# A change to a kernel

A Trainium2 kernel in raw Bass. Each change is traced through the code before it is run; then its result is given, and at the end why.

## The inputs

The reference program's inputs, by name, type and shape:

~~~text
L0_attn_u: float32 [8, 512, 128]
L0_attn_W_in: float32 [1064, 128]
L0_attn_conv_w: float32 [288, 1, 4]
L0_attn_conv_b: float32 [288]
L0_attn_dt_bias: float32 [8]
L0_attn_A_log: float32 [8]
L0_attn_D_param: float32 [8]
L0_attn_ln_gamma: float32 [256]
L0_attn_ln_beta: float32 [256]
L0_attn_W_gate: float32 [256, 256]
L0_attn_b_gate: float32 [256]
L0_attn_W_out: float32 [128, 512]
L0_ffn_shared_up: float32 [2, 64, 128]
L0_ffn_shared_down: float32 [2, 128, 64]
L0_ffn_routed_up: float32 [16, 64, 128]
L0_ffn_routed_down: float32 [16, 128, 64]
L0_ffn_router_w: float32 [16, 128]
L1_attn_Wq: float32 [128, 128]
L1_attn_bq: float32 [128]
L1_attn_Wk: float32 [128, 128]
L1_attn_bk: float32 [128]
L1_attn_Wv: float32 [128, 128]
L1_attn_bv: float32 [128]
L1_attn_Wo: float32 [128, 128]
L1_attn_bo: float32 [128]
L1_attn_g1: float32 [128]
L1_attn_b1: float32 [128]
L1_attn_W1: float32 [128, 512]
L1_attn_c1: float32 [512]
L1_attn_W2: float32 [512, 128]
L1_attn_c2: float32 [128]
L1_attn_g2: float32 [128]
L1_attn_b2: float32 [128]
L1_ffn_gate_w: float32 [8, 128]
L1_ffn_gate_b: float32 [8]
L1_ffn_w1: float32 [8, 512, 128]
L1_ffn_b1: float32 [8, 512]
L1_ffn_w2: float32 [8, 128, 512]
L1_ffn_b2: float32 [8, 128]
~~~

## The kernel

This version passes the check below. Parts that the changes do not touch are left out, as marked.

~~~python
from contextlib import ExitStack
import numpy as np
import concourse.bass as bass
from concourse import mybir
F32 = mybir.dt.float32
BF16 = mybir.dt.bfloat16
ALU = mybir.AluOpType
ACT = mybir.ActivationFunctionType
AXX = mybir.AxisListType.X
P = 128
BATCH, SEQ = 8, 512
TILES = SEQ // P
# ... lines 13 to 36 left out
def wait(eng, sem, value):
    if isinstance(value, int) and value <= 0:
        return
    eng.wait_ge(sem, value)
def live(n, c, lag):
    return not isinstance(n, int) or 0 <= n * TILES + c - lag < NT
# ... lines 43 to 48 left out
class Core:
# ... lines 50 to 54 left out
    def sem(self, name):
        return self.ctx.enter_context(self.nc.semaphore(name))
def norm_phase(nc, core, tag, x, x_loaded, w_small, n_small, n_exp, bias_row, logits, top8, xn_tokens):
    with ExitStack() as ctx:
        sb = lambda name, shape, dt=F32: ctx.enter_context(nc.sbuf_tensor(tag + name, shape, dt))
        sem = lambda name: ctx.enter_context(nc.semaphore(tag + name))
        stats = sb("stats", [P, TILES, 6])
        mean_var = sb("mean_var", [P, TILES, 2])
        var_eps = sb("var_eps", [P, TILES])
        rstd = sb("rstd", [P, TILES])
# ... lines 65 to 68 left out
        stats_done, mv_done, vareps_done, rstd_done = sem("stats_done"), sem("mv_done"), sem("vareps_done"), sem("rstd_done")
        xn_done, turned, xnT_done, small_mm, small_done, top_done = (
# ... lines 71 to 74 left out
        with nc.Block() as block:
            @block.vector
            def _(dve):
# ... lines 78 to 89 left out
                def normalise(n):
                    dve.wait_ge(rstd_done, n + 1)
                    for c in range(TILES):
                        t = n * TILES + c
                        wait(dve, turned, t - TILES + 1)
                        if xn_tokens is not None:
                            wait(dve, xnT_done, 3 * (t - TILES + 1))
                        nc.vector.tensor_scalar(xn[:, c, :], x[:, bass.ds(t * P, P)], mean_var[:, c, 0:1],
                                                rstd[:, c:c + 1], ALU.subtract, ALU.mult).then_inc(xn_done, 1)
# ... lines 99 to 165 left out
def routing0_phase(nc, core, logits, top8, dt_bias, a_log):
    with ExitStack() as ctx:
        sb = lambda name, shape, dt=F32: ctx.enter_context(nc.sbuf_tensor("r0_" + name, shape, dt))
        sem = lambda name: ctx.enter_context(nc.semaphore("r0_" + name))
# ... lines 170 to 182 left out
        dve_step, a_ready, act_ready, decay_ready, sums_ready, sums_copied = (
# ... lines 184 to 256 left out
def experts0_phase(nc, core, w_up, w_down):
    with ExitStack() as ctx:
        sb = lambda name, shape, dt=F32: ctx.enter_context(nc.sbuf_tensor("m0_" + name, shape, dt))
        sem = lambda name: ctx.enter_context(nc.semaphore("m0_" + name))
# ... lines 261 to 263 left out
        up_done, gelu_done, gates_in, spread_done, gated_done, down_done, added = (
# ... lines 265 to 270 left out
        with nc.Block() as block:
# ... lines 272 to 331 left out
            def _(dve):
                def add(n):
                    dve.wait_ge(down_done, (n + 1) * UPS)
                    here = core.x[:, bass.ds(n * SEQ, SEQ)]
# ... lines 336 to 347 left out
def skip_phase(nc, core, w_zx, w_out):
    with ExitStack() as ctx:
        sb = lambda name, shape, dt=F32: ctx.enter_context(nc.sbuf_tensor("sk_" + name, shape, dt))
        sem = lambda name: ctx.enter_context(nc.semaphore("sk_" + name))
        silu = sb("silu", [P, 2, SEQ])
        skip = sb("skip", [P, 2, SEQ])
        in_done, silu_done, skip_done, out_done, added = (
# ... lines 355 to 357 left out
        with nc.Block() as block:
# ... lines 359 to 390 left out
            def _(dve):
                def add(n):
                    dve.wait_ge(out_done, n + 1)
                    here = core.x[:, bass.ds(n * SEQ, SEQ)]
# ... lines 395 to 405 left out
def conv_phase(nc, core, w_xbc, conv_w, conv_b):
    with ExitStack() as ctx:
        sb = lambda name, shape, dt=F32: ctx.enter_context(nc.sbuf_tensor("cv_" + name, shape, dt))
        sem = lambda name: ctx.enter_context(nc.semaphore("cv_" + name))
# ... lines 410 to 415 left out
        pads_zero, in_done, first_tap, taps_done, silu_done, turned, kept = (
# ... lines 417 to 419 left out
        with nc.Block() as block:
            @block.tensor
            def _(pe):
                def project(n):
                    for m in range(3):
                        wait(pe, first_tap, 3 * (n - 1) + m + 1)
                        nc.tensor.matmul(ps_in[m][:, :], w_xbc[:, m * P:(m + 1) * P],
                                         core.xnT[:, bass.ds(n * SEQ, SEQ)], start=True, stop=True).then_inc(in_done, 1)
                def turn(n):
                    pe.wait_ge(silu_done, 3 * n + 3)
                    for c in range(TILES):
# ... lines 431 to 434 left out
                        nc.tensor.transpose(ps_turn[c % 2][:, INNER:INNER + NSTATE], b_act[:, c * P:(c + 1) * P],
                                            core.ident[0:NSTATE, 0:NSTATE]).then_inc(turned, 1)
# ... lines 437 to 443 left out
            def _(act):
                def sequence(n):
# ... lines 446 to 453 left out
                    wait(act, turned, TILES * n)
# ... lines 455 to 464 left out
            def _(dve):
# ... lines 466 to 468 left out
                def keep(n):
                    for c in range(TILES):
                        t = n * TILES + c
                        dve.wait_ge(turned, t + 1)
                        nc.vector.tensor_copy(core.x_tokens[:, bass.ds(t, 1), :].rearrange("p o c -> p (o c)"),
                                              ps_turn[c % 2][:, 0:INNER + NSTATE]).then_inc(kept, 1)
                def sequence(n):
                    for m in range(3):
                        r = ROWS[m]
                        dve.wait_ge(first_tap, 3 * n + m + 1)
                        for k in range(PAD):
                            if k:
                                dve.wait_ge(taps_done, 9 * n + 3 * m + k)
                            nc.vector.scalar_tensor_tensor(summed[0:r, m, :], padded[0:r, m, k:k + SEQ],
                                                           conv_w[0:r, TAPS * m + k:TAPS * m + k + 1], summed[0:r, m, :],
                                                           ALU.mult, ALU.add).then_inc(taps_done, 1)
# ... lines 485 to 488 left out
def ssm_phase(nc, core, w_gate, w_out, gamma, beta, b_gate, d_param):
    with ExitStack() as ctx:
        sb = lambda name, shape, dt=F32: ctx.enter_context(nc.sbuf_tensor("ss_" + name, shape, dt))
        sem = lambda name: ctx.enter_context(nc.semaphore("ss_" + name))
# ... lines 493 to 505 left out
        mean_var = sb("mean_var", [P, 2, 2])
        var_eps = sb("var_eps", [P, 2])
        rstd = sb("rstd", [P, 2])
# ... lines 509 to 516 left out
        s = type("Sems", (), {k: sem(k) for k in names.split()})
# ... lines 518 to 521 left out
        HALF = HEADS // 2
# ... lines 523 to 535 left out
        with nc.Block() as block:
            @block.gpsimd
            def _(pool):
                def prepare(n, c):
# ... lines 540 to 553 left out
                    nc.gpsimd.tensor_tensor(x_dt[:, b, :].rearrange("p (h d) -> p h d", h=HEADS), x_t,
                                            heads(of_tile(core.dt)), ALU.mult).then_inc(s.local_ready, 1)
                    nc.gpsimd.tensor_tensor(x_end[:, b, :].rearrange("p (h d) -> p h d", h=HEADS), x_t,
                                            heads(of_tile(core.w_end)), ALU.mult).then_inc(s.local_ready, 1)
                    nc.gpsimd.tensor_tensor(x_d[:, b, :].rearrange("p (h d) -> p h d", h=HEADS), x_t,
                                            heads(d_param), ALU.mult).then_inc(s.local_ready, 1)
                def root(n, c):
                    t = tile(n, c)
                    b = c % 2
                    pool.wait_ge(s.mv_done, t + 1)
                    nc.gpsimd.tensor_tensor(var_eps[:, b:b + 1], mean_var[:, b, 1:2], core.eps[:, 0:1], ALU.add).then_inc(s.vareps_done, 1)
                    wait(pool, s.norm_done, t - 1)
                    pool.wait_ge(s.vareps_done, t + 1)
                    nc.gpsimd.tensor_tensor(rstd[:, b:b + 1], var_eps[:, b:b + 1], core.minus_half[:, 0:1], ALU.pow).then_inc(s.rstd_done, 1)
                def steps(n):
                    for c in range(TILES):
                        if live(n, c, 0):
                            prepare(n, c)
                        if live(n, c, ROOT):
                            root(*back(n, c, ROOT))
                sequences(pool, steps)
            @block.tensor
            def _(pe):
# ... lines 577 to 605 left out
                def turn(n, c):
                    t = tile(n, c)
                    pe.wait_ge(s.norm_done, t + 1)
# ... lines 609 to 611 left out
                    last.then_inc(s.turned, 1)
                def gate(n):
                    pe.wait_ge(s.yT_done, 2 * TILES * (n + 1))
                    pe.wait_ge(s.added, n + 1)
# ... lines 616 to 628 left out
                def steps(n):
                    for c in range(TILES):
                        if live(n, c, 0):
                            chunk(n, c)
                        if live(n, c, TURN):
                            turn(*back(n, c, TURN))
                        if live(n, c, OUTPUTS):
                            outputs(*back(n, c, OUTPUTS))
                        if (m := sequence_due(n, c, GATE)) is not None:
                            gate(m)
                        if (m := sequence_due(n, c, OUT)) is not None:
                            out(m)
# ... lines 641 to 644 left out
            def _(act):
                def exponentials(n, c):
                    t = tile(n, c)
                    for half in range(2):
                        act.wait_ge(s.diff_done, 2 * t + half + 1)
                        here = mix[:, c % 2, half * HALF:(half + 1) * HALF, :]
                        nc.scalar.activation(here, here, ACT.Exp).then_inc(s.exp_done, 1)
                def keep(n, c):
                    t = tile(n, c)
                    act.wait_ge(s.turned, t + 1)
# ... lines 655 to 665 left out
                def steps(n):
                    for c in range(TILES):
                        if live(n, c, 0):
                            exponentials(n, c)
                        if live(n, c, TURN):
                            keep(*back(n, c, TURN))
                        if (m := sequence_due(n, c, GATE)) is not None:
                            squash(m)
# ... lines 674 to 676 left out
            def _(dve):
                dve.sem_inc(s.added, 1)
                nc.vector.tensor_scalar(half_bias[:, :], b_gate, 0.5, None, ALU.mult).then_inc(s.halves_ready, 1)
                nc.vector.tensor_scalar(half_out[:, :], w_out[:, 2 * P:4 * P], 0.5, None, ALU.mult).then_inc(s.halves_ready, 1)
                def differences(n, c):
                    t = tile(n, c)
                    for half in range(2):
                        wait(dve, s.weights_done, 2 * (t - 2) + half + 1)
                        dve.wait_ge(s.spread_done, 2 * t + half + 1)
                        here = core.cum[:, bass.ds(t, 1), half * HALF:(half + 1) * HALF].rearrange("p o h -> p (o h)")
                        nc.vector.tensor_tensor(mix[:, c % 2, half * HALF:(half + 1) * HALF, :],
                                                ps_spread[half][:, :].rearrange("p (h t) -> p h t", h=HALF),
                                                here.unsqueeze(2).to_broadcast([P, HALF, P]), ALU.subtract).then_inc(s.diff_done, 1)
                    wait(dve, s.weights_done, 2 * (t - 1))
                    dve.wait_ge(s.bc_mm, t + 1)
                    nc.vector.tensor_tensor(bc[:, c % 2, :], ps_bc[:, 0:P], core.upper[:, :], ALU.mult).then_inc(s.bc_done, 1)
                def update_state(n, c):
# ... lines 694 to 699 left out
                    fade = core.exp_total[0:NSTATE, bass.ds(tile(n, c), 1), :].rearrange("p o h -> p (o h)")
                    nc.vector.tensor_tensor(new.rearrange("p (h d) -> p h d", h=HEADS), old.rearrange("p (h d) -> p h d", h=HEADS),
                                            fade.unsqueeze(2).to_broadcast([NSTATE, HEADS, HDIM]), ALU.mult).then_inc(s.scaled_done, 1)
                    dve.wait_ge(s.scaled_done, 2 * n + c)
                    nc.vector.tensor_tensor(new, ps_state[0:NSTATE, 0:INNER], new, ALU.add).then_inc(s.state_done, 1)
                def finish(n, c):
                    t = tile(n, c)
                    b = c % 2
                    here = y[:, b, :]
                    wait(dve, s.norm_done, t - 1)
                    dve.wait_ge(s.y_mm, t + 1)
                    dve.wait_ge(s.local_ready, COPIES * (t + 1))
                    if c:
                        fade = core.exp_cum[:, bass.ds(t, 1), :].rearrange("p o h -> p (o h)")
                        nc.vector.tensor_tensor(here.rearrange("p (h d) -> p h d", h=HEADS),
                                                ps_y[:, INNER:2 * INNER].rearrange("p (h d) -> p h d", h=HEADS),
                                                fade.unsqueeze(2).to_broadcast([P, HEADS, HDIM]), ALU.mult).then_inc(s.inter_done, 1)
                        dve.wait_ge(s.inter_done, 6 * n + 2 * c - 1)
                        nc.vector.tensor_tensor(here, here, x_d[:, c, :], ALU.add).then_inc(s.inter_done, 1)
                        dve.wait_ge(s.inter_done, 6 * n + 2 * c)
                        nc.vector.tensor_tensor(here, ps_y[:, 0:INNER], here, ALU.add).then_inc(s.y_free, 1)
                    else:
                        nc.vector.tensor_tensor(here, ps_y[:, 0:INNER], x_d[:, c, :], ALU.add).then_inc(s.y_free, 1)
                    dve.wait_ge(s.y_free, t + 1)
                    nc.vector.bn_stats(stats[:, b, :], here).then_inc(s.y_done, 1)
                    dve.wait_ge(s.y_done, t + 1)
                    nc.vector.memset(core.spare[:, 0:1], 0.0)
                    nc.vector.bn_aggr(mean_var[:, b, :], stats[:, b, :]).then_inc(s.mv_done, 1)
                def weigh(n, c):
# ... lines 729 to 731 left out
                    for half in range(2):
                        dve.wait_ge(s.exp_done, 2 * t + half + 1)
                        nc.vector.scalar_tensor_tensor(weights[:, c % 2, half * HALF:(half + 1) * HALF, :],
                                                       mix[:, c % 2, half * HALF:(half + 1) * HALF, :], 1.0,
                                                       bc[:, c % 2, :].unsqueeze(1).to_broadcast([P, HALF, P]),
                                                       ALU.min, ALU.mult).then_inc(s.weights_done, 1)
                def normalise(n, c):
                    t = tile(n, c)
                    b = c % 2
                    dve.wait_ge(s.rstd_done, t + 1)
                    wait(dve, s.turned, t - 1)
                    nc.vector.tensor_scalar(y_norm[:, b, :], y[:, b, :], mean_var[:, b, 0:1], rstd[:, b:b + 1],
                                            ALU.subtract, ALU.mult).then_inc(s.norm_done, 1)
                def apply_gate(n):
                    for m in range(2):
                        dve.wait_ge(s.tanh_done, 2 * n + m + 1)
                        nc.vector.scalar_tensor_tensor(tanh[:, m, :], tanh[:, m, :], 1.0, yT[:, m, :],
                                                       ALU.add, ALU.mult).then_inc(s.gated_done, 1)
                def add(n):
                    dve.wait_ge(s.out_done, n + 2)
                    here = core.x[:, bass.ds(n * SEQ, SEQ)]
                    nc.vector.tensor_tensor(here, ps_out[:, :], here, ALU.add).then_inc(s.added, 1)
                def steps(n):
                    for c in range(TILES):
                        if live(n, c, 0):
                            differences(n, c)
                            if c < TILES - 1:
                                update_state(n, c)
                        if live(n, c, NORMALISE):
                            normalise(*back(n, c, NORMALISE))
                        if live(n, c, WEIGH):
                            weigh(*back(n, c, WEIGH))
                        if live(n, c, FINISH):
                            finish(*back(n, c, FINISH))
                        if (m := sequence_due(n, c, GATE)) is not None:
                            apply_gate(m)
                        if (m := sequence_due(n, c, ADD)) is not None:
                            add(m)
                dve.wait_ge(s.halves_ready, 2)
                sequences(dve, steps)
def attention_phase(nc, core, wq, wk, wv, bq, bk, bv, head_mask, same_head, one_hot, key_mask):
    with ExitStack() as ctx:
        sb = lambda name, shape, dt=F32: ctx.enter_context(nc.sbuf_tensor("at_" + name, shape, dt))
        sem = lambda name: ctx.enter_context(nc.semaphore("at_" + name))
        STEPS = TILES * GROUPS
        BT = P // WIN
        RING = 4
        VALUES, VALUES_OUT, SCORES, TURN, WEIGH, PACK, DIVIDE, FINAL = 5, 6, 8, 10, 12, 16, 17, 18
        x_rep = sb("x_rep", [P, BLOCKS, GROUPS, WIN])
        kT = sb("kT", [P, GROUPS, WIN + SEQ + WIN])
# ... lines 782 to 790 left out
        names = ("keys_in cleared set_up x_ready kq_mm k_done q_rows_done q_done v_mm v_done score_mm max_done diff_done exp_done turned "
                 "pv_mm packed_done inverse_done attended_done final_done")
        s = type("Sems", (), {k: sem(k) for k in names.split()})
# ... lines 794 to 798 left out
        def alive(n, u, lag):
            return not isinstance(n, int) or 0 <= n * STEPS + u - lag < BATCH * STEPS
# ... lines 801 to 814 left out
        with nc.Block() as block:
            @block.gpsimd
            def _(pool):
                half = q_spread[:, 2:4, :, :, :]
                nc.gpsimd.memset(half.rearrange("p g b h q -> p (g b h q)"), 0.0).then_inc(s.cleared, 1)
                def repeat_tokens(n, j):
# ... lines 821 to 823 left out
                    nc.gpsimd.tensor_copy(x_rep[:, j * BT:(j + 1) * BT, :, :],
                                          core.xnT[:, bass.ds(t * P, P)].rearrange("p (b q) -> p b q", q=WIN)
                                          .unsqueeze(2).to_broadcast([P, BT, GROUPS, WIN])).then_inc(s.x_ready, 1)
                def spread_queries(n, j):
# ... lines 828 to 830 left out
                    for g in range(GROUPS):
# ... lines 832 to 834 left out
                        nc.gpsimd.tensor_tensor(
                            q_spread[rows, g, j * BT:(j + 1) * BT, :, :],
                            q_rows[rows, j % 2, :].rearrange("p (b q) -> p b q", q=WIN).unsqueeze(2).to_broadcast(all_heads),
                            head_mask[rows, :].unsqueeze(1).unsqueeze(3).to_broadcast(all_heads), ALU.mult).then_inc(s.q_done, 1)
                SENDING = 4
                A_TILE = NT // (SENDING * TILES)
                def steps(n):
                    for j in range(TILES):
                        if live(n, j, 0):
                            repeat_tokens(n, j)
                        if live(n, j, 1):
                            if isinstance(n, int) and n == 0 and j == 1:
                                pool.wait_ge(s.set_up, 5)
                            if isinstance(n, int):
                                pool.wait_ge(core.scattered, 16 * A_TILE * (n * TILES + j))
                            spread_queries(*back(n, j, 1))
                        if isinstance(n, int) and n < SENDING:
                            if n == 0 and j == 0:
                                pool.wait_ge(core.cleared, 16)
                            wait(pool, s.q_done, GROUPS * (n * TILES + j))
                            for i in range(A_TILE):
                                scatter_tile(nc, core, (n * TILES + j) * A_TILE + i)
# ... lines 857 to 859 left out
                with pool.Fori(SENDING, BATCH) as n:
                    steps(n)
                spread_queries(BATCH - 1, TILES - 1)
# ... lines 863 to 866 left out
            def _(pe):
# ... lines 868 to 894 left out
                def weigh_values(n, u):
# ... lines 896 to 900 left out
                    pe.wait_ge(s.turned, t + 1)
                    half = slice(64 * (g % 2), 64 * (g % 2) + 64)
                    first = g < 2
                    for d in range(-1, BT + 1):
# ... lines 905 to 907 left out
                        b0, b1 = max(0, d - 1), min(BT - 1, d + 1)
                        nb, at = b1 - b0 + 1, b0 * 3 + d + 1 - b0
                        last = nc.tensor.matmul(ps_out[j % 2][half, (g // 2) * P + b0 * WIN:(g // 2) * P + (b1 + 1) * WIN],
# ... lines 911 to 914 left out
                def steps(n):
                    for u in range(STEPS):
                        if tile := tile_due(n, u, 0):
                            keys_queries(*tile)
                        if tile := tile_due(n, u, VALUES):
                            values(*tile)
                        if step := step_due(n, u, SCORES):
                            scores(*step)
                        if step := step_due(n, u, WEIGH):
                            weigh_values(*step)
                pe.wait_ge(s.set_up, 5)
                over_sequences(pe, steps)
                steps(BATCH)
            @block.scalar
            def _(act):
# ... lines 930 to 939 left out
                def exponential(n, u):
                    act.wait_ge(s.diff_done, n * STEPS + u + 1)
                    here = probs[:, u % RING, :]
                    nc.scalar.activation(here, here, ACT.Exp).then_inc(s.exp_done, 1)
                def pack(n, j):
                    t = TILES * n + j
                    act.wait_ge(s.pv_mm, GROUPS * (t + 1))
                    if live(n, j, 1):
                        act.wait_ge(s.attended_done, t)
                    for g in range(GROUPS):
                        for what in range(2):
                            at = 64 * (g % 2) + WIN * what
                            last = nc.scalar.activation(packed[WIN * g:WIN * (g + 1), j % 2, what, :],
                                                        ps_out[j % 2][at:at + WIN, (g // 2) * P:(g // 2 + 1) * P], ACT.Copy)
                    last.then_inc(s.packed_done, 1)
                def final(n, j):
                    t = TILES * n + j
                    act.wait_ge(s.attended_done, t + 2)
                    nc.scalar.activation(core.xnT[:, bass.ds(t * P, P)], attended[:, j % 2, :], ACT.Identity, bias=bv).then_inc(s.final_done, 1)
                def steps(n):
                    for u in range(STEPS):
                        if tile := tile_due(n, u, 0):
                            keys_queries(*tile)
                        if step := step_due(n, u, SCORES):
                            exponential(*step)
                        if tile := tile_due(n, u, PACK):
                            pack(*tile)
                        if tile := tile_due(n, u, FINAL):
                            final(*tile)
# ... lines 969 to 974 left out
                steps(BATCH)
            @block.vector
            def _(dve):
# ... lines 978 to 985 left out
                def values(n, j):
# ... lines 987 to 989 left out
                    nc.vector.tensor_tensor(v_ones[:, j * STEPS:(j + 1) * STEPS, 0:WIN], ps_v[:, :].rearrange("k (a d) -> k a d", d=WIN),
                                            heads.to_broadcast([P, STEPS, WIN]), ALU.mult).then_inc(s.v_done, 1)
# ... lines 992 to 997 left out
                def differences(n, u):
                    t = n * STEPS + u
                    dve.wait_ge(s.max_done, t + 1)
                    wait(dve, s.turned, t - RING + 1)
                    nc.vector.tensor_tensor(probs[:, u % RING, :].rearrange("p (b k) -> p b k", k=KEYS),
                                            ps_score[u % RING][:, 0:BT * KEYS].rearrange("p (b k) -> p b k", k=KEYS),
                                            largest[:, u % RING, :].unsqueeze(2).to_broadcast([P, BT, KEYS]),
                                            ALU.subtract).then_inc(s.diff_done, 1)
                def turn(n, u):
# ... lines 1007 to 1009 left out
                    nc.vector.transpose(probsT[:, u % RING, :, :].rearrange("p a q -> p (a q)"), probs[:, u % RING, :]).then_inc(s.turned, 1)
                def divide(n, j):
# ... lines 1012 to 1014 left out
                    nc.vector.reciprocal(inverse[:, :], packed[:, j % 2, 1, :]).then_inc(s.inverse_done, 1)
                    dve.wait_ge(s.inverse_done, t + 1)
                    wait(dve, s.final_done, t)
                    nc.vector.tensor_tensor(attended[:, j % 2, :], packed[:, j % 2, 0, :], inverse[:, :], ALU.mult).then_inc(s.attended_done, 1)
                def steps(n):
                    for u in range(STEPS):
                        if tile := tile_due(n, u, VALUES_OUT):
                            values(*tile)
                        if step := step_due(n, u, SCORES):
                            maximum(*step)
                        if step := step_due(n, u, TURN):
                            turn(*step)
                        if step := step_due(n, u, SCORES):
                            differences(*step)
                        if tile := tile_due(n, u, DIVIDE):
                            divide(*tile)
                over_sequences(dve, steps)
                steps(BATCH)
def mlp_phase(nc, core, wo, w_f1, w_f2, c1, bo, g1, b1, c2, g2, b2):
    with ExitStack() as ctx:
        sb = lambda name, shape, dt=F32: ctx.enter_context(nc.sbuf_tensor("ml_" + name, shape, dt))
        sem = lambda name: ctx.enter_context(nc.semaphore("ml_" + name))
        HID = FFN // P
        ALL = [P, TILES, P]
        aT = sb("aT", [P, SEQ])
        base = sb("base", ALL)
        raw = [sb("raw0", ALL), sb("raw1", ALL)]
        stats = [sb("stats0", [P, TILES, 6]), sb("stats1", [P, TILES, 6])]
        mean_var = [sb("mv0", [P, TILES, 2]), sb("mv1", [P, TILES, 2])]
        var_eps = [sb("ve0", [P, TILES]), sb("ve1", [P, TILES])]
        rstd = [sb("rstd0", [P, TILES]), sb("rstd1", [P, TILES])]
        h = sb("h", ALL)
# ... lines 1047 to 1056 stand in the diff
        tiles = lambda bank: bank[:, :].rearrange("p (c d) -> p c d", c=TILES)
        here = lambda t, n: t[:, bass.ds(n * SEQ, SEQ)].rearrange("p (c d) -> p c d", c=TILES)
        with nc.Block() as block:
# ... lines 1060 to 1101 stand in the diff
            def _(pe):
                def project(n):
                    pe.wait_ge(s.a_ready, n + 1)
                    wait(pe, raw_done[0], n)
                    for c in range(TILES):
# ... lines 1107 to 1113 stand in the diff
                    pe.wait_ge(s.hT_done, n + 1)
                    for m in range(HID):
                        if m >= 2:
                            pe.wait_ge(s.gelu_done, HID * n + m - 1)
                        nc.tensor.matmul(ps_f1[m % 2][:, :], w_f1[:, m * P:(m + 1) * P], hT[:, :], start=True, stop=True).then_inc(s.f1_mm, 1)
                    if not isinstance(n, int) or n:
                        pe.wait_ge(raw_done[1], n + 1)
                    for m in range(HID):
                        pe.wait_ge(s.gelu_done, HID * n + m + 1)
                        for c in range(TILES):
                            last = nc.tensor.matmul(ps_f2[:, c * P:(c + 1) * P], hidden[:, m, c * P:(c + 1) * P],
                                                    w_f2[:, m * P:(m + 1) * P], start=(m == 0 and c == 0), stop=(m == HID - 1),
                                                    skip_group_check=True)
                    last.then_inc(s.f2_mm, 1)
                def steps(n):
                    if live(n, 0, 0):
                        project(n)
                    if live(n, 0, 1):
                        mlp(n - 1)
                over_sequences(pe, steps)
# ... lines 1134 to 1140 stand in the diff
                    for m in range(HID):
# ... lines 1142 to 1148 stand in the diff
                def statistics(n, i):
                    for c in range(TILES):
                        nc.vector.bn_stats(stats[i][:, c, :], raw[i][:, c, :]).then_inc(stats_done[i], 1)
                    dve.wait_ge(stats_done[i], TILES * (n + 1))
# ... lines 1153 to 1181 stand in the diff
                    if live(n, 0, 1):
                        second(n - 1)
                over_sequences(dve, steps)
                steps(BATCH)
def layer1(nc, core, ins, out_rows):
    with ExitStack() as layer:
        lsb = lambda name, shape, dt=F32: layer.enter_context(nc.sbuf_tensor(name, shape, dt))
        lsem = lambda name: layer.enter_context(nc.semaphore(name))
        at_w1, n_w1 = columns(W1)
        at_c1, n_c1 = columns(C1)
        at_r1, n_r1 = columns(R1)
        w1 = lsb("w1", [P, n_w1])
        c1 = lsb("c1", [P, n_c1 + GROUPS + 2 * WIN])
        r1 = lsb("r1", [P, n_r1])
        core.xn2 = lsb("xn2", [P, NT * P])
        logits = lsb("logits1", [P, NT, EXP1])
        top8 = lsb("top1", [P, NT, 8])
        core.params1_in, core.params1_count = lsem("params1_in"), 48
        W = lambda name: w1[:, at_w1[name][0]:at_w1[name][1]]
        C = lambda name: c1[:, at_c1[name][0]:at_c1[name][1]]
        R = lambda name: r1[:, at_r1[name][0]:at_r1[name][1]]
        with nc.Block() as block:
            @block.sync
            def _(sp):
                sp.dma_start(w1[:, :], ins["w1"]).then_inc(core.params1_in, 16)
                sp.dma_start(c1[:, :], ins["c1"]).then_inc(core.params1_in, 16)
                sp.dma_start(r1[:, :], ins["r1"].partition_broadcast(P)).then_inc(core.params1_in, 16)
                sp.wait_ge(core.params1_in, 48)
        routing1(nc, core, ins, layer, logits, top8)
        norm_phase(nc, core, "n1_", core.x, None, W("w_small1"), EXP1, EXP1, R("gate_b"), logits, top8, core.xn2)
        places_phase(nc, core, logits, top8)
# ... lines 1213 to 1215 left out
        mlp_phase(nc, core, W("wo"), W("w_f1"), W("w_f2"), C("c1"), R("bo"), R("g1"), R("b1"), R("c2"), R("g2"), R("b2"))
# ... lines 1217 to 1223 left out
        for which, r in enumerate([r for r in range(GROUPS) if r != g]):
# ... lines 1225 to 1244 left out
RING = 3
def places_phase(nc, core, logits, top8):
    with ExitStack() as ctx:
        sb = lambda name, shape, dt=F32: ctx.enter_context(nc.sbuf_tensor("pl_" + name, shape, dt))
        sem = lambda name: ctx.enter_context(nc.semaphore("pl_" + name))
# ... lines 1250 to 1253 left out
        before = sb("before", [P, EXP1, NT])
# ... lines 1255 to 1261 left out
        dve_step, chosen_done, counted = sem("dve_step"), sem("chosen_done"), sem("counted")
        flat = lambda t: t[:, :, :].rearrange("p a b -> p (a b)")
        with nc.Block() as block:
# ... lines 1265 to 1271 left out
            def _(dve):
# ... lines 1273 to 1279 left out
                scan = lambda out, keep, data: step(nc.vector.tensor_tensor_scan(out, keep, data, 0.0, ALU.mult, ALU.add))
                step(tt(chosen[:, :, :], logits[:, :, :], top8[:, :, 0:1].to_broadcast(E), ALU.is_equal))
                scan(flat(order), core.restart8, flat(chosen))
                nc.vector.scalar_tensor_tensor(flat(chosen), flat(order), 1.0, flat(chosen), ALU.is_le, ALU.mult).then_inc(chosen_done, 1)
# ... lines 1284 to 1289 left out
                step(tt(before[:, :, :], before[:, :, :], counts[:, :, :], ALU.subtract))
                scan(tiles_to[:, :], core.ones[:, 0:EXP1], tiles_of[:, :])
                step(tt(start[:, :], tiles_to[:, :], tiles_of[:, :], ALU.subtract))
                step(nc.vector.tensor_scalar(start[:, :], start[:, :], float(P), None, ALU.mult))
# ... lines 1294 to 1296 left out
                step(tt(order[:, :, :], order[:, :, :], chosen[:, :, :], ALU.mult))
# ... lines 1298 to 1304 left out
def experts1_phase(nc, core, sorted_x, sorted_y, w_up, w_down, b_up, b_down):
    with ExitStack() as ctx:
        sb = lambda name, shape, dt=F32: ctx.enter_context(nc.sbuf_tensor("e1_" + name, shape, dt))
        sem = lambda name: ctx.enter_context(nc.semaphore("e1_" + name))
# ... lines 1309 to 1313 left out
        names = "x_turned xT_done up_mm up_done up_turned hT_done down_mm y_done"
        s = type("Sems", (), {k: sem(k) for k in names.split()})
        x_in = [sem(f"x_in{u}") for u in range(RING)]
        y_out = [sem(f"y_out{u}") for u in range(RING)]
        ps_x, ps_up, ps_h, ps_y = core.bank[0], core.bank[1:4], core.bank[4:7], core.bank[7]
        ROUNDS = SLOTS // RING
        expert_of = lambda eng, slot: eng.value_load(core.slot_expert[0:1, bass.ds(slot, 1)], min_val=0, max_val=EXP1 - 1)
# ... lines 1321 to 1327 left out
        with nc.Block() as block:
            @block.sync
            def _(sp):
                sp.wait_ge(core.scattered, 16 * NT)
                def steps(r):
                    for u in range(RING):
                        if going(r, u, 0):
                            slot = r * RING + u
                            wait(sp, s.x_turned, slot - RING + 1)
                            sp.dma_start(x[:, u, :], sorted_x[bass.ds(slot * P, P), :]).then_inc(x_in[u], 16)
                rounds(sp, steps)
            @block.gpsimd
            def _(pool):
                def steps(r):
                    for u in range(RING):
                        slot = r * RING + u
                        pool.wait_ge(s.y_done, slot + 2)
                        pool.dma_start(sorted_y[bass.ds(slot * P, P), :], y[:, u, :]).then_inc(y_out[u], 16)
# ... lines 1346 to 1349 left out
            def _(pe):
# ... lines 1351 to 1355 left out
                def widen(r, u):
# ... lines 1357 to 1360 left out
                    nc.tensor.matmul(ps_up[u][:, :], xT[:, u, :], w_up[:, bass.ds(e * EDIM1, EDIM1)], start=True, stop=True).then_inc(s.up_mm, 1)
                def turn_up(r, u):
                    slot = r * RING + u
                    pe.wait_ge(s.up_done, slot + 1)
                    wait(pe, s.hT_done, slot - RING + 1)
# ... lines 1366 to 1368 left out
                def narrow(r, u):
                    slot = r * RING + u
                    e = expert_of(pe, slot)
                    pe.wait_ge(s.hT_done, slot + 1)
                    if not isinstance(slot, int) or slot:
                        pe.wait_ge(s.y_done, slot + 1)
                    for k in range(HID1):
                        last = nc.tensor.matmul(ps_y[:, 0:P], hT[:, u, k * P:(k + 1) * P], w_down[:, bass.ds((e * HID1 + k) * P, P)],
                                                start=(k == 0), stop=(k == HID1 - 1))
                    last.then_inc(s.down_mm, 1)
                def steps(r):
                    for u in range(RING):
                        for lag, what in ((0, turn), (1, widen), (2, turn_up), (3, narrow)):
                            if going(r, u, lag):
                                what(r + (u - lag) // RING, (u - lag) % RING)
# ... lines 1384 to 1387 left out
            def _(act):
                def steps(r):
                    for u in range(RING):
                        if going(r, u, 0):
                            slot = r * RING + u
                            act.wait_ge(s.x_turned, slot + 1)
                            wait(act, s.up_mm, slot - RING + 1)
                            nc.scalar.activation(xT[:, u, :], ps_x[:, 0:P], ACT.Copy).then_inc(s.xT_done, 1)
                        if going(r, u, 2):
                            q, v = r + (u - 2) // RING, (u - 2) % RING
                            slot = q * RING + v
                            act.wait_ge(s.up_turned, slot + 1)
                            wait(act, s.down_mm, slot - RING + 1)
                            nc.scalar.activation(hT[:, v, :], ps_h[v][:, :], ACT.Relu).then_inc(s.hT_done, 1)
# ... lines 1402 to 1404 left out
            def _(dve):
                dve.sem_inc(s.y_done, 1)
                dve.wait_ge(core.experts_in, 16 * 4)
                def bias_up(r, u):
# ... lines 1409 to 1412 left out
                    nc.vector.tensor_tensor(up[:, u, :], ps_up[u][:, :], b_up[:, bass.ds(e * EDIM1, EDIM1)], ALU.add).then_inc(s.up_done, 1)
                def bias_down(r, u):
# ... lines 1415 to 1419 left out
                    nc.vector.tensor_tensor(y[:, u, :], ps_y[:, 0:P], b_down[:, bass.ds(e * P, P)], ALU.add).then_inc(s.y_done, 1)
                def steps(r):
                    for u in range(RING):
                        if going(r, u, 1):
                            bias_up(r + (u - 1) // RING, (u - 1) % RING)
                        if going(r, u, 3):
                            bias_down(r - 1, u)
                rounds(dve, steps)
                steps(ROUNDS)
def gather_phase(nc, core, out_rows):
    with ExitStack() as ctx:
        gathered = [ctx.enter_context(nc.semaphore(f"gathered{n}")) for n in range(BATCH)]
        added, out_done = ctx.enter_context(nc.semaphore("added")), ctx.enter_context(nc.semaphore("out_done"))
        with nc.Block() as block:
            @block.gpsimd
            def _(pool):
                for t in range(NT):
                    nc.gpsimd.indirect_dma_start(
                        out=core.xn2[:, t * P:(t + 1) * P], out_offset=None, in_=core.sorted_y,
                        in_offset=bass.IndirectOffsetOnAxis(ap=core.place[:, t:t + 1], axis=0)).then_inc(gathered[t // TILES], 16)
            @block.vector
            def _(dve):
                for n in range(BATCH):
                    here = slice(n * SEQ, (n + 1) * SEQ)
                    dve.wait_ge(gathered[n], 16 * TILES)
                    nc.vector.tensor_tensor(core.x[:, here], core.x[:, here], core.xn2[:, here], ALU.add).then_inc(added, 1)
            @block.sync
            def _(sp):
                for n in range(BATCH):
                    sp.wait_ge(added, n + 1)
                    sp.dma_start(out_rows[:, n * TILES:(n + 1) * TILES, :],
                                 core.x[:, n * SEQ:(n + 1) * SEQ].rearrange("p (c d) -> p c d", d=P)).then_inc(out_done, 16)
                sp.wait_ge(out_done, 16 * BATCH)
# ... lines 1453 to 1456 left out
    core.place = lsb("place", [P, NT], mybir.dt.uint32)
    core.slot_expert = lsb("slot_expert", [P, SLOTS], mybir.dt.int32)
    core.more_in, zero_set = layer.enter_context(nc.semaphore("more_in")), layer.enter_context(nc.semaphore("zero_set"))
    core.cleared = layer.enter_context(nc.semaphore("cleared"))
    core.scattered = layer.enter_context(nc.semaphore("scattered"))
    core.sorted_x = nc.dram_tensor("sorted_x", (SLOTS * P, P), F32, kind="Internal").ap()
    core.sorted_y = nc.dram_tensor("sorted_y", (SLOTS * P, P), F32, kind="Internal").ap()
# ... lines 1464 to 1473 left out
    core.strict = more[:, 0:P]
    width = NT * EXP1
    core.restart8 = more[:, P:P + width]
    core.restart32 = more[:, P + width:P + 2 * width]
    core.multiples = more[:, P + 2 * width:P + 2 * width + NT]
    core.slot_numbers = more[:, P + 3 * width:P + 3 * width + SLOTS]
def scatter_tile(nc, core, t):
    nc.gpsimd.indirect_dma_start(
        out=core.sorted_x, out_offset=bass.IndirectOffsetOnAxis(ap=core.place[:, t:t + 1], axis=0),
        in_=core.xn2[:, t * P:(t + 1) * P], in_offset=None).then_inc(core.scattered, 16)
def experts1_load(nc, core, ins, layer):
    lsb = lambda name, shape, dt=F32: layer.enter_context(nc.sbuf_tensor(name, shape, dt))
    widths = {"w_up1": EXP1 * EDIM1, "w_down1": EXP1 * EDIM1, "b_up1": EXP1 * EDIM1, "b_down1": EXP1 * P}
    core.expert_weights = [lsb(name, [P, width]) for name, width in widths.items()]
    core.experts_in = layer.enter_context(nc.semaphore("experts_in"))
    with nc.Block() as block:
        @block.sync
        def _(sp):
            for name, to in zip(widths, core.expert_weights):
                source = ins[name].partition_broadcast(P) if name.startswith("b_") else ins[name]
                sp.dma_start(to[:, :], source).then_inc(core.experts_in, 16)
def experts1_arrays(a):
    row = lambda v, n: np.broadcast_to(np.asarray(v, np.float32), (P, n))
# ... lines 1497 to 1499 left out
    return {
        "more_consts": np.concatenate([np.triu(np.ones((P, P)), 1), row(np.arange(width) % EXP1 != 0, width),
                                       row(np.arange(width) % NT != 0, width), row(multiples, width), row(np.arange(SLOTS), SLOTS)],
# ... lines 1503 to 1509 left out
def build(nc, ins, out, last_phase=99):
    with ExitStack() as ctx:
        core = Core(nc, ctx)
        sb, sem = core.sb, core.sem
        core.banks = ctx.enter_context(nc.psum_tensor("banks", [P, 8, 512], F32))
        core.bank = [core.banks[:, i, :] for i in range(8)]
        core.x = sb("x", [P, NT * P])
        core.xnT = sb("xnT", [P, NT * P])
# ... lines 1518 to 1524 left out
        core.ident, core.upper, core.ones = consts[:, 0:P], consts[:, P:2 * P], consts[:, 2 * P:3 * P]
        core.minus_half, core.eps = consts[:, 3 * P:3 * P + 64], consts[:, 3 * P + 64:4 * P]
        core.spare = sb("spare", [P, 1])
        core.restart = sb("restart", [P, NT * EXP0])
        x_in = [sem("x_in_first"), sem("x_in_rest")]
        core.params_in, out_done = sem("params_in"), sem("x_out_done")
        core.params_count = 16 * 5
# ... lines 1532 to 1536 left out
        def load_x(sp, n):
            sp.dma_start(core.x[:, n * SEQ:(n + 1) * SEQ].rearrange("p (c d) -> p c d", d=P),
                         x_rows[:, n * TILES:(n + 1) * TILES, :]).then_inc(x_in[min(n, 1)], 16)
        with nc.Block() as block:
            @block.sync
            def _(sp):
# ... lines 1543 to 1548 left out
                for n in range(1, BATCH):
# ... lines 1550 to 1575 left out
        with nc.Block() as block:
            @block.sync
            def _(sp):
                for n in range(BATCH):
                    sp.dma_start(out_rows[:, n * TILES:(n + 1) * TILES, :],
                                 core.x[:, n * SEQ:(n + 1) * SEQ].rearrange("p (c d) -> p c d", d=P)).then_inc(out_done, 16)
                sp.wait_ge(out_done, 16 * BATCH)
def kernel(**inputs):
# ... lines 1584 to 1628 left out
~~~

## The check

Each version is built for the chip and then run in the instruction-level simulator with its race detector on. The run must end, and the outputs must be finite and agree with the reference within bounds. A version can fail by a data race, a semaphore race, a deadlock, NaN or inf, wrong values, a read of memory that it has not written, or a refusal by the build. The simulator fills memory that was never written with NaN and refuses most reads of bytes that still belong to an earlier tile.

## Change 1, to the kernel above

~~~diff
--- before.py
+++ after.py
@@ -1047,10 +1047,10 @@
         h_c2 = sb("h_c2", ALL)
         hT = sb("hT", [P, SEQ])
         hidden = sb("hidden", [P, HID, SEQ])
-        names = "a_ready base_part base_ready wo_mm h_part h_done h_c2_done turned hT_done f1_mm gelu_done f2_mm tail_part added"
+        names = "a_ready base_ready wo_mm h_done h_c2_done turned hT_done f1_mm gelu_done f2_mm x_b2_done added"
         s = type("Sems", (), {k: sem(k) for k in names.split()})
-        raw_done, stats_done, mv_done, vareps_done, rstd_done, norm_done = (
-            [sem(f"{k}{i}") for i in range(2)] for k in ("raw_done", "stats_done", "mv_done", "vareps_done", "rstd_done", "norm_done"))
+        raw_done, stats_done, mv_done, vareps_done, rstd_done, scaled_done = (
+            [sem(f"{k}{i}") for i in range(2)] for k in ("raw_done", "stats_done", "mv_done", "vareps_done", "rstd_done", "scaled_done"))
         ps_wo, ps_turn, ps_f2 = core.bank[0], core.bank[1], core.bank[2]
         ps_f1 = core.bank[3:5]
         row = lambda r: r.unsqueeze(1).to_broadcast(ALL)
@@ -1060,42 +1060,27 @@
             @block.gpsimd
             def _(pool):
                 def inputs(n):
-                    wait(pool, s.wo_mm, n)
-                    nc.gpsimd.tensor_copy(aT[:, :], core.xnT[:, bass.ds(n * SEQ, SEQ)]).then_inc(s.a_ready, 1)
                     wait(pool, raw_done[0], n)
-                    nc.gpsimd.tensor_copy(base[:, :, :], here(core.xn2, n)).then_inc(s.base_part, 1)
-                    pool.wait_ge(s.base_part, n + 1)
-                    nc.gpsimd.tensor_tensor(base[:, :, :], base[:, :, :], row(bo), ALU.add).then_inc(s.base_ready, 1)
+                    nc.gpsimd.tensor_tensor(base[:, :, :], here(core.xn2, n), row(bo), ALU.add).then_inc(s.base_ready, 1)
+                    nc.gpsimd.tensor_tensor(here(core.x, n), here(core.x, n), row(b2), ALU.add).then_inc(s.x_b2_done, 1)
                 def root(n, i):
                     pool.wait_ge(mv_done[i], TILES * (n + 1))
                     nc.gpsimd.tensor_tensor(var_eps[i][:, :], mean_var[i][:, :, 1], core.eps[:, 0:TILES], ALU.add).then_inc(vareps_done[i], 1)
                     pool.wait_ge(vareps_done[i], n + 1)
                     nc.gpsimd.tensor_tensor(rstd[i][:, :], var_eps[i][:, :], core.minus_half[:, 0:TILES], ALU.pow).then_inc(rstd_done[i], 1)
-                def scale_h(n):
-                    pool.wait_ge(norm_done[0], TILES * (n + 1))
-                    wait(pool, s.turned, n)
-                    wait(pool, s.h_c2_done, n)
-                    nc.gpsimd.tensor_tensor(h[:, :, :], raw[0][:, :, :], row(g1), ALU.mult).then_inc(s.h_part, 1)
-                    pool.wait_ge(s.h_part, n + 1)
-                    nc.gpsimd.tensor_tensor(h[:, :, :], h[:, :, :], row(b1), ALU.add).then_inc(s.h_done, 1)
-                    pool.wait_ge(s.h_done, n + 1)
+                def add_c2(n):
+                    pool.wait_ge(s.h_done, TILES * (n + 1))
                     if live(n, 0, 1):
                         pool.wait_ge(raw_done[1], n + 1)
                     nc.gpsimd.tensor_tensor(h_c2[:, :, :], h[:, :, :], row(c2), ALU.add).then_inc(s.h_c2_done, 1)
-                def finish(n):
-                    pool.wait_ge(norm_done[1], TILES * (n + 1))
-                    r = raw[1][:, :, :]
-                    nc.gpsimd.tensor_tensor(r, r, row(g2), ALU.mult).then_inc(s.tail_part, 1)
-                    pool.wait_ge(s.tail_part, 2 * n + 1)
-                    nc.gpsimd.tensor_tensor(r, r, row(b2), ALU.add).then_inc(s.tail_part, 1)
                 def steps(n):
                     if live(n, 0, 0):
                         inputs(n)
                         root(n, 0)
-                        scale_h(n)
                     if live(n, 0, 1):
                         root(n - 1, 1)
-                        finish(n - 1)
+                    if live(n, 0, 0):
+                        add_c2(n)
                 over_sequences(pool, steps)
                 steps(BATCH)
             @block.tensor
@@ -1107,7 +1092,7 @@
                         last = nc.tensor.matmul(ps_wo[:, c * P:(c + 1) * P], aT[:, c * P:(c + 1) * P], wo, start=True, stop=True)
                     last.then_inc(s.wo_mm, 1)
                 def mlp(n):
-                    pe.wait_ge(s.h_done, n + 1)
+                    pe.wait_ge(s.h_done, TILES * (n + 1))
                     for c in range(TILES):
                         last = nc.tensor.transpose(ps_turn[:, c * P:(c + 1) * P], h[:, c, :], core.ident[:, :])
                     last.then_inc(s.turned, 1)
@@ -1134,7 +1119,10 @@
                 steps(BATCH)
             @block.scalar
             def _(act):
-                def steps(n):
+                def inputs(n):
+                    wait(act, s.wo_mm, n)
+                    nc.scalar.activation(aT[:, :], core.xnT[:, bass.ds(n * SEQ, SEQ)], ACT.Copy).then_inc(s.a_ready, 1)
+                def mlp(n):
                     act.wait_ge(s.turned, n + 1)
                     nc.scalar.activation(hT[:, :], ps_turn[:, :], ACT.Copy).then_inc(s.hT_done, 1)
                     wait(act, s.f2_mm, n)
@@ -1142,7 +1130,13 @@
                         act.wait_ge(s.f1_mm, HID * n + m + 1)
                         nc.scalar.activation(hidden[:, m, :], ps_f1[m % 2][:, :], ACT.Gelu_apprx_tanh,
                                              bias=c1[:, m:m + 1]).then_inc(s.gelu_done, 1)
+                def steps(n):
+                    if live(n, 0, 0):
+                        inputs(n)
+                    if live(n, 0, 1):
+                        mlp(n - 1)
                 over_sequences(act, steps)
+                steps(BATCH)
             @block.vector
             def _(dve):
                 dve.sem_inc(raw_done[1], 1)
@@ -1153,29 +1147,36 @@
                     nc.vector.memset(core.spare[:, 0:1], 0.0)
                     for c in range(TILES):
                         nc.vector.bn_aggr(mean_var[i][:, c, :], stats[i][:, c, :]).then_inc(mv_done[i], 1)
-                def normalise(n, i):
+                def normalise(n, i, gain, shift, to, done):
+                    dve.wait_ge(mv_done[i], TILES * (n + 1))
+                    for c in range(TILES):
+                        nc.vector.scalar_tensor_tensor(raw[i][:, c, :], raw[i][:, c, :], mean_var[i][:, c, 0:1], gain,
+                                                       ALU.subtract, ALU.mult).then_inc(scaled_done[i], 1)
+                    dve.wait_ge(scaled_done[i], TILES * (n + 1))
                     dve.wait_ge(rstd_done[i], n + 1)
                     for c in range(TILES):
-                        nc.vector.tensor_scalar(raw[i][:, c, :], raw[i][:, c, :], mean_var[i][:, c, 0:1], rstd[i][:, c:c + 1],
-                                                ALU.subtract, ALU.mult).then_inc(norm_done[i], 1)
+                        nc.vector.scalar_tensor_tensor(to(c), raw[i][:, c, :], rstd[i][:, c:c + 1], shift(c),
+                                                       ALU.mult, ALU.add).then_inc(done, 1)
                 def first(n):
                     dve.wait_ge(s.wo_mm, n + 1)
                     dve.wait_ge(s.base_ready, n + 1)
-                    wait(dve, s.h_part, n)
+                    wait(dve, s.h_done, TILES * n)
                     nc.vector.tensor_tensor(raw[0][:, :, :], tiles(ps_wo), base[:, :, :], ALU.add).then_inc(raw_done[0], 1)
                     dve.wait_ge(raw_done[0], n + 1)
                     statistics(n, 0)
-                    normalise(n, 0)
+                    wait(dve, s.turned, n)
+                    wait(dve, s.h_c2_done, n)
+                    normalise(n, 0, g1, lambda c: b1, lambda c: h[:, c, :], s.h_done)
                 def second(n):
                     dve.wait_ge(s.f2_mm, n + 1)
                     dve.wait_ge(s.h_c2_done, n + 1)
+                    wait(dve, s.added, TILES * n)
                     nc.vector.tensor_tensor(raw[1][:, :, :], tiles(ps_f2), h_c2[:, :, :], ALU.add).then_inc(raw_done[1], 1)
                     dve.wait_ge(raw_done[1], n + 2)
                     statistics(n, 1)
-                    normalise(n, 1)
-                    dve.wait_ge(s.tail_part, 2 * n + 2)
-                    nc.vector.tensor_tensor(here(core.x, n), here(core.x, n), raw[1][:, :, :], ALU.add).then_inc(s.added, 1)
-                    dve.wait_ge(s.added, n + 1)
+                    dve.wait_ge(s.x_b2_done, n + 1)
+                    x_tile = lambda c: core.x[:, bass.ds((n * TILES + c) * P, P)]
+                    normalise(n, 1, g2, x_tile, x_tile, s.added)
                 def steps(n):
                     if live(n, 0, 0):
                         first(n)
~~~

### Trace

1. Hunks in order.
- Names: `base_part`, `h_part`, `tail_part` and `norm_done` go; `x_b2_done` and the pair `scaled_done` come. No buffer changes size.
- Pool: the aT copy leaves; `base` is made in one add from `core.xn2` and `bo`; `core.x` segment n gets `b2` added in place. `scale_h` and `finish` go; `add_c2` runs after `root(n - 1, 1)`.
- PE: `mlp` waits `h_done` at `TILES * (n + 1)`.
- ACT: gains the aT copy, and its mlp half now lags by one step, with a trailing `steps(BATCH)`.
- DVE: `normalise` becomes two `scalar_tensor_tensor` passes, writing `h` or `core.x` directly; waits on `h_done`, `turned`, `h_c2_done`, `added`, `x_b2_done` are placed around it.

2. Do leftover uses of removed names exist? The `mlp_phase` lines are printed or in the diff. `h_part` was used in `scale_h` and `first`, both rewritten; `tail_part` in `finish` and `second`; `norm_done` in `normalise`, `scale_h`, `finish`. None remains. Every new name has an incrementer: `x_b2_done` by Pool, once per n; `scaled_done[i]` by DVE, 4 per n; `h_done` and `added` by DVE, 4 per n. Each of these has a single incrementing engine.

3. aT moved to ACT. `wait(act, s.wo_mm, n)` then the copy, `a_ready` +1. Trip 0: no wait, `a_ready`=1; PE `project(0)` waits 1. Trip 3: ACT waits `wo_mm` 3, so PE's matmuls of n=2 have read aT before it is overwritten. Trip 7 waits 7. `steps(8)`: `live(8,0,0)` tests 32 < 32, false, so no ninth copy; `live(8,0,1)` tests 31, true, so `mlp(7)` runs. ACT had no trailing call before and had no lag; now it has both, eight mlp runs in all. `core.xnT` was last written by ACT's `final` in an earlier Block, and the old Pool copy crossed that same Block boundary from another engine.

4. Could ACT's new order stall PE? At step n ACT does `inputs(n)` (needs `wo_mm` n, from PE step n-1), then `mlp(n-1)`. PE does `project(n)` (needs `a_ready` n+1 and `raw_done[0]` n), then `mlp(n-1)`: `h_done` 4n, `turned`, `hT_done` n. ACT supplies `hT_done` after `turned` n. `f2_mm` n-1 is PE's previous mlp. The f1/gelu ping-pong is unaltered. No circle among these two.

5. Full cycle with DVE and Pool, trip n=3. DVE `first(3)`: `wo_mm` 4, `base_ready` 4, `h_done` 12, all from earlier work or `project(3)`/`inputs(3)`. Then `turned` 3 is PE `mlp(2)`'s transposes, which need only `h_done` 12. `h_c2_done` 3 is Pool `add_c2(2)`, in Pool step 2; it waits `h_done` 12 and `raw_done[1]` 3, the latter from `second(1)` (1 initial + 2 runs = 3), in DVE step 2. Pool `root(1,1)` before it needs `mv_done[1]` 8, from `second(1)`, which needs `h_c2_done` 2 from Pool step 1. Then `root(3,0)` needs `mv_done[0]` 16, issued by DVE before it blocks on `rstd_done[0]` 4. DVE's waits on `turned` and `h_c2_done` come after the statistics, so Pool's root is fed. Pool then waits `mv_done[1]` 12 from `second(2)`, which comes after `first(3)`; `second(2)` needs `f2_mm` 3 and `h_c2_done` 3. Everything advances.

6. First and last trips. n=0: `live(0,0,1)` is false, so Pool does inputs, root, `add_c2(0)` with no `raw_done[1]` wait; `h_c2_done`=1. n=8: Pool only `root(7,1)`, waiting `mv_done[1]` 32; DVE `second(7)` waits `f2_mm` 8, `h_c2_done` 8, `x_b2_done` 8. The totals match.

7. Lagged dynamic waits: if the unseen `over_sequences` loops from 1, `wait(act, s.f2_mm, n)` and `wait(dve, s.added, TILES * n)` get a runtime 0. Is that a hazard? A >= 0 wait is met at once by its meaning. `divide` in attention has `wait(dve, s.final_done, t)` with a lag of 17 in 16 steps, which reaches t = 0 in the same way. The helper is left out, so how a runtime zero is built is not shown; nothing printed forbids it.

8. DVE read after write on its own queue. The Trainium skill's page on VectorE warns that the drain does not make a same-engine read safe. Stage 1 reads `mean_var`: `dve.wait_ge(mv_done[i], TILES * (n + 1))` precedes it. Stage 2 reads `raw` from stage 1: `dve.wait_ge(scaled_done[i], TILES * (n + 1))` covers all four tiles. `rstd` is covered by `rstd_done`. Stage 1 overwrites `raw` after bn_stats read it; `stats_done` was waited before bn_aggr. Each pair has its own wait.

9. Overwrites between trips. `raw[0]` written in `first(n)` after `h_done` 4n, when stage 2 of n-1 has completed. `raw[1]` after `added` 4n. `h` written after `turned` n (PE's read) and `h_c2_done` n (Pool's read). `h_c2` written after `raw_done[1]` n+1, the add that read n-1's value. `base` after `raw_done[0]` n. `rstd[0]` rewritten by Pool after `mv_done[0]` of the next trip, which DVE issues only after its `h_done` wait, so stage 2 is past; for `rstd[1]` the `added` wait does the same. `mean_var` rewritten after DVE's `rstd_done` wait (Pool's read) and `scaled_done` wait (its own). No unordered pair appears.

10. `core.x` now has two writers. Pool: `here(core.x, n) + row(b2)`, `x_b2_done` +1. DVE: `dve.wait_ge(s.x_b2_done, n + 1)` before `normalise(n, 1, ...)`, whose output and third input are `core.x` at `(n * TILES + c) * P`, the same 512 columns in four slices. Pool at n+1 touches the next segment. The scatter DMAs read `core.xn2`, which Pool only reads here. The removed final `dve.wait_ge(s.added, n + 1)` guarded `raw[1]` reuse; the new `added` wait replaces it, and later readers of x are in later Blocks.

11. Operands and values. Stage 1: (raw − mean)·gain, scalar [P,1], gain [P,128]; stage 2: (·)·rstd + shift. For i=0 shift is `b1`, giving the old h. For i=1 shift is x + b2, giving x + b2 + norm·g2, the old sum reordered. All operands are fp32 SBUF tensors with 128 partitions starting at 0, so the different-quadrant hang of the VectorE page cannot arise. Pool touches no PSUM.

12. PSUM: bank 0 is written by PE after `raw_done[0]` n, bank 1 after the previous `hT_done`, bank 2 after `raw_done[1]`, and banks 3 and 4 follow `gelu_done`. ACT reads 1, 3 and 4; DVE reads 0 and 2. No two engines share a bank unordered.

13. Weighing: no fault was found. The riskiest new access is DVE's in-place update of `core.x` behind Pool's `b2` add, closed by `dve.wait_ge(s.x_b2_done, n + 1)`. The remaining doubt is the runtime-zero wait of step 7, under an unseen helper. The forecast is that the version passes.

Verdict before the run: it passes the check (chance of passing: 90 in 100).

### Result

The version passed the check.

## Why change 1 passed

A near version failed with a data race:

~~~text
RaceCondition: Single-core race (core 0)
READ(ml_mv0) without proper synchronization with prior op WRITE(ml_mv0) which is DVE instruction #1580, but this READ is only synchronized with DVE instructions through #1578.
Prior Instruction I-5841 : DVE BNStatsAggregate out=[dt.float32@ml_mv0_set:[[8, 128], [1, 2]]] in=[dt.float32@ml_stats0_set:[[24, 128], [1, 6]]]  update:S[ml_mv_done0]++1
[cut]
~~~

From that version to this one:

~~~diff
--- before.py
+++ after.py
@@ -1149,4 +1149,5 @@
                         nc.vector.bn_aggr(mean_var[i][:, c, :], stats[i][:, c, :]).then_inc(mv_done[i], 1)
                 def normalise(n, i, gain, shift, to, done):
+                    dve.wait_ge(mv_done[i], TILES * (n + 1))
                     for c in range(TILES):
                         nc.vector.scalar_tensor_tensor(raw[i][:, c, :], raw[i][:, c, :], mean_var[i][:, c, 0:1], gain,
~~~

The change splits `normalise` into two passes and moves the first read of `mean_var` ahead of the wait on `rstd_done`. In the kernel before the change, `dve.wait_ge(rstd_done[i], n + 1)` stood before the only pass. Pool raises `rstd_done` after waiting on `mv_done`, so that one wait also ordered DVE's reads of `mean_var`. In the new order stage 1 runs without it, and the added `dve.wait_ge(mv_done[i], TILES * (n + 1))` takes its place.

The near version differs by that line alone. Its message names a read of `ml_mv0` not ordered after the `bn_aggr` (`BNStatsAggregate`) that raises `ml_mv_done0`. The reader is cut; likely it is stage 1's `scalar_tensor_tensor` with `mean_var[i][:, c, 0:1]`, since Pool's `root` waits on `mv_done` itself. The waits on `turned` and `h_c2_done` in `first` do not cover the write.

The rule is on the skill's VectorE page: the drain does not make a same-engine read after write safe, and a semaphore does. The message enforces it. The page also says one intervening DVE op removes the measured stale read. Here three DVE instructions lie between each tile's `bn_aggr` and its read, so harm on a chip is not shown (not run).

The second pass has its own waits, on `scaled_done` and `rstd_done`.

The trace in hindsight. The forecast was right. Step 8 decided it: it names the `mv_done` wait as what orders stage 1's read of `mean_var`, the line missing in the near version.

Step 5 is false in "which need only `h_done` 12": PE's `mlp(2)` also stands behind `project(3)` on its queue, which waits `a_ready` 4 and `raw_done[0]` 3. Both are met, so its finding stands.

Step 7 rests on left-out lines: `over_sequences`, `tile_due`, the definition of `t` in `divide`, and `GROUPS`, which its "16 steps" takes as 4. It also leaned on "nothing printed forbids it". The pass settles that doubt for the build and simulator only. The other counts recompute correctly.

To carry over. When a DVE pass is moved ahead of a wait on another engine, check which of its reads that wait was covering indirectly. Each still needs a wait that covers its producer, even on the same engine, where an explicit drain serves too.
